# Moving the router mean and router weight products from the first attention group into the weight-preparation phase, on PSUM bank 3

A Trainium2 kernel in raw Bass, reviewed for correctness before it was run.

## The reference

~~~python
import numpy as np
import jax
import jax.numpy as jnp
def _softmax(x, axis=-1):
    return jax.nn.softmax(x, axis=axis)
def _gelu(x):
    return jax.nn.gelu(x, approximate=True)
def _silu(x):
    return jax.nn.silu(x)
def _sigmoid(x):
    return jax.nn.sigmoid(x)
def _layernorm(x, axis=-1, eps=1e-05):
    m = jnp.mean(x, axis=axis, keepdims=True)
    v = jnp.var(x, axis=axis, keepdims=True)
    return (x - m) / jnp.sqrt(v + eps)
def _scatter_add(tgt, idx, src, axis=0):
    return tgt.at[idx].add(src)
def _segment_sum(src, seg, n):
    return jax.ops.segment_sum(src, seg, n)
kernel_name = 'mk_lm_tower_d1_tok_ids1024_r4_c0cdb6'
def setup_inputs(seed: int=0):
    np.random.seed(seed)
    _w = jnp.asarray
    def _rec_inputs():
        import jax
        import jax.numpy as jnp
        _rk = jax.random.key(seed)
        x = jax.random.randint(jax.random.fold_in(_rk, 1), (4, 1024), 0, 12564, jnp.int32)
        return x
    x = _rec_inputs()
    def _L0_tok_setup():
        import jax, jax.numpy as jnp
        import numpy as np
        VOCAB = 50257
        D_MODEL = 256
        N_BASES = 4
        B, S = (8, 2048)
        key = jax.random.key(seed)
        k1, k2, k3, k4 = jax.random.split(key, 4)
        x = jax.random.randint(k1, (B, S), 0, VOCAB, dtype=jnp.int32).astype(jnp.int64)
        coeff_weight = jax.random.normal(k2, (VOCAB, N_BASES), dtype=jnp.float32)
        base_embed_weight = jax.random.normal(k3, (N_BASES, D_MODEL), dtype=jnp.float32)
        lang_bias = jax.random.normal(k4, (N_BASES, D_MODEL), dtype=jnp.float32)
        return {'x': x, 'lang_id': 2, 'coeff_weight': coeff_weight, 'base_embed_weight': base_embed_weight, 'lang_bias': lang_bias}
    _L0_tok_all = _L0_tok_setup()
    _L0_tok_in = {k: v for k, v in _L0_tok_all.items() if k in ('coeff_weight', 'base_embed_weight', 'lang_bias')}
    del _L0_tok_all
    def _L0_attn_setup():
        import jax, jax.numpy as jnp
        import numpy as np
        import math
        B, S, D, H = (4, 512, 256, 16)
        DK = D // H
        key = jax.random.key(seed)
        ks = jax.random.split(key, 5)
        scale = 1.0 / math.sqrt(D)
        return {'x': jax.random.normal(ks[0], (B, S, D), dtype=jnp.float32), 'Wv': jax.random.normal(ks[1], (D, D), dtype=jnp.float32) * scale, 'bv': jax.random.normal(ks[2], (D,), dtype=jnp.float32) * scale, 'Wo': jax.random.normal(ks[3], (D, D), dtype=jnp.float32) * scale, 'bo': jax.random.normal(ks[4], (D,), dtype=jnp.float32) * scale}
    _L0_attn_all = _L0_attn_setup()
    _L0_attn_in = {k: v for k, v in _L0_attn_all.items() if k in ('Wv', 'bv', 'Wo', 'bo')}
    del _L0_attn_all
    def _L0_ffn_setup():
        import jax, jax.numpy as jnp
        import numpy as np
        NUM_EXPERTS = 8
        TOP_K = 2
        MOE_DIM = 512
        def _moe_forward(x, moe_router, moe_w13, moe_w2):
            b, s, d = x.shape
            x_flat = x.reshape(b * s, d)
            router_logits = jnp.einsum('td,de->te', x_flat, moe_router)
            topk_logits, topk_idx = jax.lax.top_k(router_logits, TOP_K)
            topk_weights = jax.nn.softmax(topk_logits, axis=-1).astype(x.dtype)
            tokens = x_flat.shape[0]
            expert_ids = topk_idx.reshape(tokens * TOP_K)
            dispatch_weights = topk_weights.reshape(tokens * TOP_K)
            sort_idx = jnp.argsort(expert_ids, axis=0)
            token_ids = jnp.arange(tokens * TOP_K, dtype=jnp.int32) // TOP_K
            token_ids_sort = token_ids[sort_idx]
            x_sort = x_flat[token_ids_sort]
            w_sort = dispatch_weights[sort_idx].astype(x_flat.dtype)
            group_sizes = jnp.bincount(expert_ids, length=NUM_EXPERTS).astype(jnp.int32)
            w13_out = jax.lax.ragged_dot(x_sort, moe_w13, group_sizes)
            gate, up = jnp.split(w13_out, [MOE_DIM], axis=-1)
            hidden = jax.nn.silu(gate) * up
            out_dispatch = jax.lax.ragged_dot(hidden, moe_w2, group_sizes)
            out_flat = jnp.zeros_like(x_flat).at[token_ids_sort].add(out_dispatch * w_sort[:, None], mode='drop')
            return out_flat.reshape(b, s, d)
        key = jax.random.key(seed)
        k1, k2, k3, k4 = jax.random.split(key, 4)
        B, S, D = (4, 512, 256)
        x = jax.random.normal(k1, (B, S, D), dtype=jnp.float32)
        moe_router = jax.random.normal(k2, (D, NUM_EXPERTS), dtype=jnp.float32) * 0.02
        moe_w13 = jax.random.normal(k3, (NUM_EXPERTS, D, 2 * MOE_DIM), dtype=jnp.float32) * 0.02
        moe_w2 = jax.random.normal(k4, (NUM_EXPERTS, MOE_DIM, D), dtype=jnp.float32) * 0.02
        return {'x': x, 'moe_router': moe_router, 'moe_w13': moe_w13, 'moe_w2': moe_w2}
    _L0_ffn_all = _L0_ffn_setup()
    _L0_ffn_in = {k: v for k, v in _L0_ffn_all.items() if k in ('moe_router', 'moe_w13', 'moe_w2')}
    del _L0_ffn_all
    return {'x': x, 'L0_tok_coeff_weight': _L0_tok_in['coeff_weight'], 'L0_tok_base_embed_weight': _L0_tok_in['base_embed_weight'], 'L0_tok_lang_bias': _L0_tok_in['lang_bias'], 'L0_attn_Wv': _L0_attn_in['Wv'], 'L0_attn_bv': _L0_attn_in['bv'], 'L0_attn_Wo': _L0_attn_in['Wo'], 'L0_attn_bo': _L0_attn_in['bo'], 'L0_ffn_moe_router': _L0_ffn_in['moe_router'], 'L0_ffn_moe_w13': _L0_ffn_in['moe_w13'], 'L0_ffn_moe_w2': _L0_ffn_in['moe_w2']}
def reference(x, L0_tok_coeff_weight, L0_tok_base_embed_weight, L0_tok_lang_bias, L0_attn_Wv, L0_attn_bv, L0_attn_Wo, L0_attn_bo, L0_ffn_moe_router, L0_ffn_moe_w13, L0_ffn_moe_w2):
    import jax
    import jax.numpy as jnp
    def _L0_tok_ref(x, lang_id, coeff_weight, base_embed_weight, lang_bias):
        import jax, jax.numpy as jnp
        import numpy as np
        VOCAB = 50257
        D_MODEL = 256
        N_BASES = 4
        B, S = (8, 2048)
        coeff = jax.nn.softmax(coeff_weight[x], axis=-1)
        bases = base_embed_weight + lang_bias
        scale = jnp.sqrt(jnp.asarray(bases.shape[1], dtype=bases.dtype))
        out = jnp.einsum('bsn,nd->bsd', coeff, bases) * scale
        out = out + lang_bias[lang_id] * 0.1
        return out
    def _L0_attn_ref(x, Wv, bv, Wo, bo):
        import jax, jax.numpy as jnp
        import numpy as np
        import math
        B, S, D, H = (4, 512, 256, 16)
        DK = D // H
        b, s, d = x.shape
        h, dk = (H, DK)
        p = jnp.einsum('bsd,ed->bse', x, Wv) + bv
        p = p.reshape(b, s, h, dk).transpose(0, 2, 1, 3)
        q = k = v = p
        scores = jnp.einsum('bhqd,bhkd->bhqk', q, k) / math.sqrt(dk)
        attn = jax.nn.softmax(scores, axis=-1)
        out = jnp.einsum('bhqk,bhkd->bhqd', attn, v)
        out = out.reshape(b, s, h * dk)
        return jnp.einsum('bsd,ed->bse', out, Wo) + bo
    def _L0_ffn_ref(x, moe_router, moe_w13, moe_w2):
        import jax, jax.numpy as jnp
        import numpy as np
        NUM_EXPERTS = 8
        TOP_K = 2
        MOE_DIM = 512
        def _moe_forward(x, moe_router, moe_w13, moe_w2):
            b, s, d = x.shape
            x_flat = x.reshape(b * s, d)
            router_logits = jnp.einsum('td,de->te', x_flat, moe_router)
            topk_logits, topk_idx = jax.lax.top_k(router_logits, TOP_K)
            topk_weights = jax.nn.softmax(topk_logits, axis=-1).astype(x.dtype)
            tokens = x_flat.shape[0]
            expert_ids = topk_idx.reshape(tokens * TOP_K)
            dispatch_weights = topk_weights.reshape(tokens * TOP_K)
            sort_idx = jnp.argsort(expert_ids, axis=0)
            token_ids = jnp.arange(tokens * TOP_K, dtype=jnp.int32) // TOP_K
            token_ids_sort = token_ids[sort_idx]
            x_sort = x_flat[token_ids_sort]
            w_sort = dispatch_weights[sort_idx].astype(x_flat.dtype)
            group_sizes = jnp.bincount(expert_ids, length=NUM_EXPERTS).astype(jnp.int32)
            w13_out = jax.lax.ragged_dot(x_sort, moe_w13, group_sizes)
            gate, up = jnp.split(w13_out, [MOE_DIM], axis=-1)
            hidden = jax.nn.silu(gate) * up
            out_dispatch = jax.lax.ragged_dot(hidden, moe_w2, group_sizes)
            out_flat = jnp.zeros_like(x_flat).at[token_ids_sort].add(out_dispatch * w_sort[:, None], mode='drop')
            return out_flat.reshape(b, s, d)
        return _moe_forward(x, moe_router, moe_w13, moe_w2)
    h = _L0_tok_ref(x, 2, L0_tok_coeff_weight, L0_tok_base_embed_weight, L0_tok_lang_bias)
    h = h + _L0_attn_ref(_layernorm(h, axis=-1), L0_attn_Wv, L0_attn_bv, L0_attn_Wo, L0_attn_bo)
    h = h + _L0_ffn_ref(_layernorm(h, axis=-1), L0_ffn_moe_router, L0_ffn_moe_w13, L0_ffn_moe_w2)
    return h
_drawn_inputs = setup_inputs
def setup_inputs(seed=0):
    import zlib
    import numpy as np
    out = dict(_drawn_inputs(seed))
    spreads = {}
    factors = {'L0_attn_bv': 8.0,
     'L0_attn_bo': 8.0,
     'L0_ffn_moe_router': 8.0,
     'L0_ffn_moe_w13': 8.0,
     'L0_ffn_moe_w2': 8.0}
    for name, (base, spread) in spreads.items():
        noise = np.random.default_rng([zlib.crc32(name.encode()), seed]).standard_normal(out[name].shape)
        drawn = base * np.exp(spread * noise) if base else spread * noise
        out[name] = jnp.asarray(drawn.astype(out[name].dtype))
    for name, factor in factors.items():
        out[name] = (out[name] * factor).astype(out[name].dtype)
    return out
~~~

## The kernel before

This version passed the check below.

Parts that the change does not touch are left out, as marked.

~~~python
import math
from contextlib import ExitStack
import concourse.bass as bass
from concourse import mybir
F32 = mybir.dt.float32
BF16 = mybir.dt.bfloat16
F16 = mybir.dt.float16
I32 = mybir.dt.int32
U32 = mybir.dt.uint32
ALU = mybir.AluOpType
ACT = mybir.ActivationFunctionType
X = mybir.AxisListType.X
ds = bass.ds
P = 128
NBATCH, S, D = 4, 1024, 256
T = NBATCH * S
NT = T // P
KT = S // P
H = 16
DK = D // H
NB = 4
NA = NB + 1
E, FF = 8, 512
PART = 32
NSPLIT = 6
HG = H // 4
XR0 = 64
XC0 = XR0 + NA
XROWS = XC0 + NB
QROWS = XROWS + NA * NA
ONE_PAIR = 0x3F803F80
NJ = D // DK
NR = S // NJ
ETILES = 2 * T // P + E
ECOLS = ETILES + 2
USUAL = ETILES - 4
SAFE = 40.0
XW = D + 2
DE = D + E
SLOTS = T // P
TROWS = 3 * P
FREE = 2
XBUF = 4
WIDE, BUFS, RING = 3, 2, 4
EARLY = 3
GROUPS = NBATCH * HG
GITEMS = 4 * 2 * KT
GQUADS = GITEMS // 4
ITEMS = GROUPS * GITEMS
UNITS = -(-ITEMS // WIDE)
EPS = 1e-5
ROOM = 11000
EXPERTS_ROOM = 7200
TINY = 1e-30
# ... lines 55 to 81 left out
def attention(g, ins, out, sem, tmp, early, late, initial):
    PS, w13, w2 = g.PS, ins["w13"], ins["w2"]
    wo_s = g.shared[:, EARLY * 4 * D + RING * WIDE * 512:].rearrange("p (c d) -> p c d", c=2)
    base_s, lb_s, cst_s = early("base_s", [NB, D]), early("lb_s", [NB, D]), early("cst_s", [NB, D])
    bt, bc, msum = g.bt_ext[:, 0:D], early("bc", [NB, D]), early("msum", [NB, 2])
    wvT_s, bc_bc = early("wvT_s", [P, 2, D]), early("bc_bc", [P, 2, NB, NB])
    m5T, bv_s = early("m5T", [P, 2, NA]), early("bv_s", [P, 2])
# ... lines 89 to 111 left out
    u1, u2 = tmp("u1", [P, 512], BF16), tmp("u2", [P, 512], BF16)
    ures, rc = tmp("ures", [P, 512]), tmp("rc", [P, 2, E])
    first_rows = tmp.room[:, 0:XBUF * XW]
    assert tmp.at >= XBUF * XW
# ... lines 116 to 121 left out
    z, z_blk = tmp("z", [P, 2, 4, NJ // 2, NB]), tmp("z_blk", [P, 2, 2, P])
    h1s, xn, rows = tmp("h1s", [P, 2, 2, DE]), tmp("xn", [P, 2, D]), tmp("rows", [P, 2, 2, XW], I32)
    rows_h, rows_f = rows[:].bitcast(F16), rows[:].bitcast(F32)
    top, top_i, top_f = tmp("top", [P, 2, 8]), tmp("top_i", [P, 2, 8], U32), tmp("top_f", [P, 2, 2])
# ... lines 126 to 132 left out
    WB = 3
# ... lines 134 to 147 left out
    tile_hot = z_blk[:].rearrange("p g k r -> p (g k r)")[:, 0:4 * ECOLS].rearrange("p (k t) -> p k t", k=4)
    u_mm, u_read, u_step, qf_ready = sem("u_mm"), sem("u_read"), sem("u_step"), sem("qf_ready")
    scores_ready, exp_done, summed = sem("scores_ready"), sem("exp_done"), sem("a_summed")
    acc_copied = sem("acc_copied")
# ... lines 152 to 160 left out
    wo_in, blank_in, ex_in = sem("wo_in"), sem("blank_in"), sem("ex_in")
    router_mm, router_copied = sem("router_mm"), sem("router_copied")
    blk_ready, pair_mm, pair_copied = sem("blk_ready"), sem("pair_mm"), sem("pair_copied")
    near_ready, near_mm = sem("near_ready"), sem("near_mm")
# ... lines 165 to 167 left out
    ACC, UB = 6, 7
    LAST = GROUPS - 1
    BC, BCT, PROD, M5T, KMOV, MMASK = range(1, 7)
    ZT, TRI, TOT = 256, 288, 288 + 2 * E
# ... lines 172 to 178 left out
    BESIDE = W13 + EARLY
# ... lines 180 to 196 left out
    def sync(sp):
# ... lines 198 to 211 left out
        def weights_and_keys():
# ... lines 213 to 218 left out
            sp.dma_start(wvT_s[:], ins["wvT"].rearrange("(c p) e -> p c e", p=P)).then_inc(wv_in, 16)
            sp.dma_start(g.rt_s[:], ins["router"].rearrange("(c p) e -> p c e", p=P)).then_inc(later_in, 16)
            sp.dma_start(g.bo_col[:], ins["bo_col"]).then_inc(later_in, 16)
            sp.dma_start(g.bo_s[:], ins["bo"]).then_inc(later_in, 16)
            sp.dma_start(g.woT_s[:, :, 0:D], ins["woT"].rearrange("(c p) e -> p c e", p=P)).then_inc(later_in, 16)
            sp.dma_start(wo_s, ins["wo"].rearrange("(c p) d -> p c d", p=P)).then_inc(wo_in, 16)
            sp.wait_ge(kr_ready, 2)
            for n in range(NA):
# ... lines 227 to 229 left out
            sp.dma_start(g.kr_rows, kr[XR0:XC0, :]).then_inc(kr_saved, 16)
            sp.wait_ge(router_copied, 3)
            sp.dma_start(g.resid[XC0:XROWS, :], g.bt_ext[:]).then_inc(ex_in, 16)
        def heads_of_batches():
            sp.wait_ge(heads_ready, 1)
# ... lines 235 to 262 left out
    def tensor(pe):
        def query_product(grp, half):
            n, b, hg = 2 * grp + half, grp // HG, grp % HG
            if n >= 1:
                pe.wait_ge(u_read, n)
            if initial and half == 0 and grp == 1:
                pe.wait_ge(pair_copied, KT // 2)
# ... lines 270 to 301 left out
        def fold(grp):
            pe.wait_ge(acc_copied, grp + 1)
            pe.wait_ge(u_read, min(2 * grp + 4, 2 * GROUPS))
            if grp >= 1:
                pe.wait_ge(rank_read, grp)
# ... lines 307 to 310 left out
            if batch is not None:
                pe.wait_ge(xT_copied, 2 * batch + 2)
            batch = preparing(grp, 2)
            if batch is not None:
                pe.wait_ge(own_read, batch + 1)
            for i in range(4):
                last = pe.matmul(PS[:, UB, 64 * i:64 * i + 64], acc_s[:, P * i:P * i + P],
                                 g.fold_sel[:], start=True, stop=True)
            last.then_inc(folded, 1)
        def turn(grp):
            pe.wait_ge(fold_read, grp + 1)
            for kk in range(2):
                last = pe.transpose(PS[0:NR, UB, ZT + P * kk:ZT + P * kk + P],
                                    z[:, grp % 2, 2 * kk:2 * kk + 2].rearrange("p h j n -> p (h j n)"), g.ident[:])
            last.then_inc(z_turned, 1)
        def tile_rows(grp, kk):
            t = tile_of(grp, kk)
            if initial and grp == 0:
                pe.wait_ge(ex_in, 16)
                pe.wait_ge(heads_ready, 1)
                pe.wait_ge(router_copied, 5)
            if initial and grp == HG:
                pe.wait_ge(heads_in, 16 * (NBATCH - 1))
            if kk == 0:
                pe.wait_ge(z_placed, grp + 1)
            else:
                pe.wait_ge(h_copied, 2 * grp + 1)
            pe.matmul(PS[:, UB, 0:DE], g.xT[0:XROWS, P * t:P * t + P], g.resid[:], start=True, stop=False)
            pe.matmul(PS[:, UB, 0:DE], z_blk[:, grp % 2, kk, :], g.pair[:, t % KT, :], start=False, stop=True).then_inc(h_mm, 1)
        def last_residuals():
            for kk in range(2):
                t = tile_of(LAST, kk)
                pe.matmul(PS[:, kk, 0:DE], g.xT[0:XROWS, P * t:P * t + P], g.resid[:], start=True, stop=False)
        def last_rows():
            pe.wait_ge(z_placed, LAST + 1)
            for kk in range(2):
                t = tile_of(LAST, kk)
                pe.matmul(PS[:, kk, 0:DE], z_blk[:, LAST % 2, kk, :], g.pair[:, t % KT, :], start=False, stop=True).then_inc(h_mm, 1)
        def slot_table():
            pe.wait_ge(hot_ready, 1)
            for k in range(4):
                pe.matmul(PS[:, 0, 0:ECOLS], row_hot[:, k, :], tile_hot[:, k, :], start=k == 0, stop=False)
            pe.wait_ge(table_copied, 1)
            pe.matmul(PS[:, 0, 0:ECOLS], table_f[:], g.ident[:, 0:ECOLS], start=False, stop=True).then_inc(table_turned, 1)
        def rank(grp):
            pe.wait_ge(chosen_ready, grp + 1)
            pe.wait_ge(u_read, min(2 * grp + 6, 2 * GROUPS))
            batch = preparing(grp + 1, 1)
            if batch is not None:
                pe.wait_ge(xT_copied, 2 * batch + 1)
            batch = preparing(grp + 1, 2)
            if batch is not None:
                pe.wait_ge(xq_copied, batch + 1)
            if initial and grp + 1 == GROUPS - HG:
                pe.wait_ge(flag_set, 1)
            pick = chosen[:].rearrange("p t e -> p (t e)")
            pe.matmul(PS[:, UB, TRI:TRI + 2 * E], g.tri_b[:], pick, start=True, stop=True)
            pe.matmul(PS[:, UB, TOT:TOT + 2 * E], g.ones_b[:], pick, start=True, stop=True).then_inc(rank_mm, 1)
        def pair_product(k):
            pe.wait_ge(blk_ready, k + 1)
            if k >= 1:
                pe.wait_ge(pair_copied, k)
            if k == KT // 2:
                pe.wait_ge(u_read, 4)
            for c in range(2):
                last = pe.matmul(PS[:, UB, 0:DE], m_blk[:, k % 2, c].rearrange("p h j n -> p (h j n)"),
                                 g.woT_s[:, c, :], start=c == 0, stop=c == 1)
            last.then_inc(pair_mm, 1)
        def router_mean():
            pe.wait_ge(later_in, 64)
            pe.wait_ge(u_read, 2)
            for c in range(2):
                last = pe.matmul(PS[:, UB, 0:E], g.ones[:], g.rt_s[:, c, :], start=c == 0, stop=c == 1)
            last.then_inc(router_mm, 1)
        def router_products():
            pe.wait_ge(wo_in, 16)
            pe.wait_ge(router_copied, 1)
            for c in range(2):
                for k in range(2):
                    pe.matmul(PS[:, UB, 16 + E * c:16 + E * c + E], wo_s[:, k, P * c:P * c + P], rc[:, k, :],
                              start=k == 0, stop=k == 1)
            for k in range(2):
                last = pe.matmul(PS[0:NB, UB, 48:48 + E], g.bcT[:, k, :], rc[:, k, :], start=k == 0, stop=k == 1)
            last.then_inc(router_mm, 1)
        def bias_rows():
            pe.wait_ge(router_copied, 4)
            for c in range(2):
                pe.matmul(PS[0:H, UB, 64:64 + DE], g.m_rep[:, :, NB], g.woT_s[:, c, :], start=c == 0, stop=False)
            pe.matmul(PS[0:H, UB, 64:64 + D], g.ones[0:1, 0:H], g.bo_s[:], start=False, stop=False)
            for c in range(2):
                last = pe.matmul(PS[0:H, UB, 64 + D:64 + DE], bo_wide[:, c, :], rc[:, c, :], start=False, stop=c == 1)
            last.then_inc(router_mm, 1)
        def turn_tokens(batch, half, bank):
            pe.wait_ge(xtok_ready, batch + 1)
            for t in range(4):
                last = pe.transpose(PS[0:QROWS, bank, P * t:P * t + P], xtok[:, 4 * half + t, :], g.ident[:])
            last.then_inc(xT_mm, 1)
        def turn_keys(batch, bank):
            pe.wait_ge(ak_ready, batch + 1)
            for t in range(KT):
                last = pe.transpose(PS[:, bank, :].bitcast(BF16)[:, P * t:P * t + P],
                                    ak_rep[:, t].rearrange("p k r -> p (k r)"), g.identb[:])
            last.then_inc(ak_mm, 1)
        def own_scores(batch, bank):
            pe.wait_ge(xT_copied, 2 * batch + 2)
            for c in range(2):
                last = pe.matmul(PS[PART * c:PART * c + H, bank, :], kq[XR0:QROWS, :],
                                 g.xT[XR0:QROWS, S * batch + 512 * c:S * batch + 512 * c + 512], start=True, stop=True)
            last.then_inc(own_mm, 1)
        def weights_and_keys():
            pe.wait_ge(dve_out, BC)
            for c in range(2):
                last = pe.transpose(PS[:, 0, NB * c:NB * c + NB], bc[:, P * c:P * c + P], g.ident[0:NB, 0:NB])
            last.then_inc(pe_step, 1)
            pe.wait_ge(dve_out, BCT)
            pe.wait_ge(wv_in, 16)
            for c in range(2):
                for k in range(2):
                    last = pe.matmul(PS[:, 1, NB * c:NB * c + NB], wvT_s[:, k, P * c:P * c + P], g.bcT[:, k, :],
                                     start=k == 0, stop=k == 1)
            last.then_inc(pe_step, 1)
            pe.wait_ge(dve_out, PROD)
            for k in range(2):
                last = pe.matmul(PS[:, 3, 0:NB * NB], g.ones[:], bc_bc[:, k].rearrange("p m n -> p (m n)"),
                                 start=k == 0, stop=k == 1)
            last.then_inc(pe_step, 1)
            pe.wait_ge(dve_out, KMOV)
            for k in range(2):
                last = pe.matmul(PS[XR0:XC0, 4, :], m5T[:, k, :], kmov[:, k].rearrange("p h r -> p (h r)"),
                                 start=k == 0, stop=k == 1)
            last.then_inc(pe_step, 1)
            for k in range(2):
                last = pe.matmul(PS[0:PART, 6, :], m5_rows[:, k, :], kmov[:, k].rearrange("p h r -> p (h r)"),
                                 start=k == 0, stop=k == 1)
            last.then_inc(pe_step, 1)
            pe.wait_ge(dve_out, MMASK)
            for k in range(2):
                last = pe.matmul(PS[:, 5, 0:H * NA], mod_sel[:], mmask[:, k].rearrange("p h n -> p (h n)"),
                                 start=k == 0, stop=k == 1)
            last.then_inc(pe_step, 1)
        def warm(bank, count):
            for _ in range(count):
                pe.matmul(PS[:, bank, :], g.xq[XR0:P, 0:P], g.xq[XR0:P, 0:512], start=True, stop=True)
        def worst_own():
            pe.wait_ge(all_ready, 1)
            pe.transpose(PS[0:1, UB, 0:H], all_own[:], g.ident[0:H, 0:H]).then_inc(all_mm, 1)
        def after(quad):
            grp, at = quad // GQUADS, quad % GQUADS
            if initial and grp == 0:
                if at == 0:
                    router_mean()
                if at == 1:
                    router_products()
                if at == 3:
                    bias_rows()
                    pe.wait_ge(router_copied, 5)
                if at in (4, 5, 6, 7):
                    pair_product(at - 4)
                if at in (11, 12, 13, 14):
                    pair_product(at - 7)
            f = first_gap(grp)
            second = f + 4 if grp == LAST else f + 6
            if grp >= 1:
                if at == f:
                    fold(grp - 1)
                if at == f + 1:
                    turn(grp - 1)
                if at in (f + 3, second):
                    tile_rows(grp - 1, int(at == second))
            if at in (f + 7, f + 9) and 1 <= grp < GROUPS - 1:
                query_product(grp + 1, int(at == f + 9))
            if at in (8, 10) and grp == 0:
                query_product(1, int(at == 10))
            ready = max(12, f + 10)
            if at == ready and preparing(grp, 1):
                pe.wait_ge(u_read, 2 * grp + 4)
                turn_tokens(preparing(grp, 1), 0, UB)
            if at == ready and preparing(grp, 2):
                pe.wait_ge(u_read, 2 * grp + 4)
                turn_keys(preparing(grp, 2), UB)
            if at == ready and initial and grp == GROUPS - HG:
                pe.wait_ge(u_read, 2 * grp + 4)
                worst_own()
            if at == (10 if grp == LAST else 14) and grp >= 1:
                rank(grp - 1)
            if at == 15 and preparing(grp, 1):
                pe.wait_ge(rank_read, grp)
                turn_tokens(preparing(grp, 1), 1, UB)
            if at == 15 and preparing(grp, 2):
                pe.wait_ge(rank_read, grp)
                own_scores(preparing(grp, 2), UB)
        def first_gap(grp):
            return next(at for at in (1, 2, 3) if gap_follows(GQUADS * grp + at))
        def gap_follows(quad):
            return quad % 3 == 2
        if initial:
            weights_and_keys()
            pe.wait_ge(xq_set, 1)
            warm(UB, 12)
            turn_tokens(0, 0, 0)
            turn_tokens(0, 1, 1)
            turn_keys(0, 2)
            pe.wait_ge(kq_in, 16 * NA)
            pe.wait_ge(kr_copied, 1)
            own_scores(0, 4)
            warm(UB, 5)
        query_product(0, 0)
        if initial:
            warm(ACC, 4)
        query_product(0, 1)
        if initial:
            warm(ACC, 2)
        for u in range(BUFS - 1):
            scores(u)
        if initial:
            warm(ACC, 6)
        quad, waiting = 0, None
        for u in range(UNITS):
            if u + BUFS - 1 < UNITS:
                scores(u + BUFS - 1)
            if waiting is not None:
                after(waiting)
                waiting = None
            while 4 * quad + 3 < WIDE * u and 4 * quad + 3 < ITEMS:
                sums(quad)
                if gap_follows(quad) and quad % GQUADS != GQUADS - 1:
                    waiting = quad
                else:
                    after(quad)
                quad += 1
        if waiting is not None:
            after(waiting)
        while quad < ITEMS // 4:
            sums(quad)
            after(quad)
            quad += 1
        last_residuals()
        fold(LAST)
        warm(4, 2)
        turn(LAST)
        warm(4, 4)
        last_rows()
        warm(4, 6)
        rank(LAST)
        pe.wait_ge(pos_ready, GROUPS)
        warm(4, 11)
        slot_table()
        warm(4, 8)
        pe.wait_ge(near_ready, 1)
        pe.matmul(PS[0:1, 5, 0:1], near_p[:], g.ones[:, 0:1], start=True, stop=True).then_inc(near_mm, 1)
        for n in range(18):
            pe.matmul(PS[:, 0, :], g.ones_b[:], g.ak[:, 0:512], start=True, stop=True)
    def gpsimd(pool):
        def low(n):
            pool.wait_ge(w_hi, n + 1)
            pool.tensor_tensor(pieces[n][2], raw(n), pieces[n][1], ALU.subtract).then_inc(w_lo, 1)
        def note(grp):
            pool.wait_ge(pos_ready, grp + 1)
            for k in range(2):
                for kk in range(2):
                    pool.indirect_dma_start(g.slots, bass.IndirectOffsetOnAxis(
                        pos_i[:, grp % 2, 2 * k + kk:2 * k + kk + 1].bitcast(U32), 0),
                        g.pair_no[:, tile_of(grp, kk), k:k + 1], None,
                        bounds_check=TROWS * P - 1, oob_is_err=True).then_inc(noted[grp % 2], 16)
        def gather(batch):
            for t in range(KT * batch, KT * batch + KT):
                pool.indirect_dma_start(g.cw[:, t, :], None, ins["coeff"],
                                        bass.IndirectOffsetOnAxis(g.xi[:, t:t + 1].bitcast(U32), 0)).then_inc(gathered[batch], 16)
        def values(batch):
            pool.wait_ge(xtok_ready, batch + 1)
            for c in range(2):
                last = pool.tensor_copy(g.va[:, KT * batch:KT * batch + KT, c, 8 * c:8 * c + NA], xa)
            last.then_inc(va_ready, 1)
        def constants():
            step = Chain(pool, pool_step)
            own_head = g.xT[0:H, 0:S]
            step(pool.memset(g.xT[0:XR0, 0:S], 0.0))
            step(pool.memset(own_head, 1.0))
            step(pool.affine_select(own_head, own_head, [[1, S]], ALU.is_ge, 0.0, 0, -NR))
            pool.affine_select(own_head, own_head, [[-1, S]], ALU.is_ge, 0.0, NR - 1, NR).then_inc(heads_ready, 1)
            step(pool.memset(g.fold_sel[:], 0.0))
            picks = g.fold_sel[:].rearrange("p (c s r) -> p c s r", c=2, s=4)
            step(pool.affine_select(picks, picks, [[-8, 2], [-32, 4], [-1, 8]], ALU.not_equal, 1.0, 0, 1))
            step(pool.affine_select(tri_f[:], g.ones[:], [[1, P]], ALU.is_gt, 0.0, 0, -1))
            step(pool.tensor_copy(g.tri_b[:], tri_f[:]))
            step(pool.memset(g.ones_b[:], 1.0))
# ... lines 597 to 701 left out
    def vector(dve):
        link = Chain(dve, dve_step)
        def query_features(grp, half):
# ... lines 705 to 707 left out
            dve.wait_ge(u_step, 2 * n + 1)
            dve.scalar_tensor_tensor(ures[:], u1[:], g.part_c[:, 0:1], PS[:, UB, :], ALU.mult, ALU.add).then_inc(u_read, 1)
            dve.wait_ge(u_read, n + 1)
            dve.tensor_copy(u2[:], ures[:]).then_inc(u_step, 1)
            dve.wait_ge(u_step, 2 * n + 2)
# ... lines 713 to 736 left out
        def copy_rows(grp, kk):
            dve.wait_ge(h_mm, 2 * grp + kk + 1)
            if kk == 0 and grp >= 2:
                dve.wait_ge(h_stored[grp % 2], 16 * (grp // 2))
            dve.tensor_copy(h1s[:, grp % 2, kk, :], PS[:, kk if grp == LAST else UB, 0:DE]).then_inc(h_copied, 1)
        def choose(grp):
            logit = h1s[:, grp % 2, :, D:DE]
            dve.wait_ge(h_copied, 2 * grp + 2)
            for kk in range(2):
# ... lines 746 to 943 left out
            dve.tensor_scalar(g.flag[:], worst[:, 1:2], -1.0, 1.0, ALU.mult, ALU.add).then_inc(flag_set, 1)
        def weights_and_keys():
            def give(instruction):
                instruction.then_inc(dve_out, 1)
            dve.memset(g.krb[:], 0.0)
            dve.memset(g.ones[:], 1.0)
            dve.memset(xtok[:, :, 0:XR0], 0.0)
            dve.wait_ge(const_ready, 1)
            link(dve.tensor_scalar(g.ident[:], mod_i[:], float(P), None, ALU.is_equal))
            link(dve.tensor_copy(g.identb[:], g.ident[:]))
            dve.wait_ge(const_ready, 2)
            link(dve.tensor_scalar(head_i[:], head_i[:], 4, None, ALU.logical_shift_right))
            link(dve.tensor_scalar(head_mask[:], head_i[:], 0.0, None, ALU.is_equal))
            dve.memset(g.va[:], 0.0).then_inc(va_zeroed, 1)
            dve.wait_ge(small_in, 16 * 7)
            link(dve.tensor_tensor(base_s[:], base_s[:], lb_s[:], ALU.add))
            link(dve.tensor_scalar(cst_s[:], cst_s[:], 0.1, None, ALU.mult))
            link(dve.scalar_tensor_tensor(bt, base_s[:], float(D) ** 0.5, cst_s[:], ALU.mult, ALU.add))
            link(dve.reduce_sum(msum[:, 0:1], bt, X))
            link(dve.tensor_scalar(msum[:, 1:2], msum[:, 0:1], -1.0 / D, None, ALU.mult))
            give(dve.tensor_scalar(bc[:], bt, msum[:, 1:2], None, ALU.add))
            dve.memset(kq[XR0:QROWS, :], 0.0).then_inc(kr_ready, 1)
            dve.memset(rep[:], 0.0)
            dve.memset(m5_rows[:], 0.0)
            dve.wait_ge(pe_step, 1)
            give(dve.tensor_copy(g.bcT[:], PS[:, 0, 0:2 * NB].rearrange("p (c n) -> p c n", c=2)))
            dve.wait_ge(dve_out, BCT)
            give(dve.tensor_tensor(bc_bc[:], g.bcT[:].unsqueeze(3).to_broadcast([P, 2, NB, NB]),
                                   g.bcT[:].unsqueeze(2).to_broadcast([P, 2, NB, NB]), ALU.mult))
            dve.memset(g.xq[:].bitcast(U32), ONE_PAIR).then_inc(xq_set, 1)
            dve.wait_ge(pe_step, 2)
            dve.tensor_copy(m5T[:, :, NB:NA], bv_s[:].unsqueeze(2))
            give(dve.tensor_copy(m5T[:, :, 0:NB], PS[:, 1, 0:2 * NB].rearrange("p (c n) -> p c n", c=2)))
            dve.wait_ge(dve_out, M5T)
            link(dve.tensor_scalar(rep[:, :, 0:NSPLIT * NA].rearrange("p c (s n) -> p c s n", n=NA),
                                   m5T[:].unsqueeze(2).to_broadcast([P, 2, NSPLIT, NA]), 1.0 / DK ** 0.5, None, ALU.mult))
            dve.tensor_copy(m5_rows[:, :, 0:NSPLIT * NA].rearrange("p c (s n) -> p c s n", n=NA),
                            m5T[:].unsqueeze(2).to_broadcast([P, 2, NSPLIT, NA]))
            for c in range(2):
                last = dve.tensor_tensor(kmov[:, c], rep[:, c].unsqueeze(1).to_broadcast([P, H, PART]),
                                         head_mask[:, c].unsqueeze(2).to_broadcast([P, H, PART]), ALU.mult)
            give(last)
            for c in range(2):
                dve.tensor_tensor(mmask[:, c], m5T[:, c].unsqueeze(1).to_broadcast([P, H, NA]),
                                  head_mask[:, c].unsqueeze(2).to_broadcast([P, H, NA]), ALU.mult)
            link(dve.tensor_scalar(mod_i[:], mod_i[:], DK - 1, None, ALU.bitwise_and))
            give(dve.tensor_scalar(mod_sel[:], mod_i[:], 0.0, None, ALU.is_equal))
            dve.wait_ge(pe_step, 3)
            link(dve.tensor_scalar(g.vb[:], PS[:, 3, 0:NB * NB], 1.0 / D, None, ALU.mult))
            dve.memset(ak_one[:, :, NSPLIT * NA:PART], 0.0)
            dve.wait_ge(const_ready, 3)
            dve.tensor_copy(g.row_no[:], g.iota_p[:])
            link(dve.tensor_scalar(g.iota_p[:], g.iota_p[:], PART - 1, None, ALU.bitwise_and))
            link(dve.tensor_copy(g.part_r[:], g.iota_p[:]))
            for col, lowest in ((0, 3 * NA), (1, 5 * NA)):
                dve.tensor_scalar(g.part_c[:, col:col + 1], g.part_r[:], float(lowest), -1.0, ALU.is_ge, ALU.mult)
            dve.memset(g.pat[:], 0.0).then_inc(dve_step, 1)
            link.n += 1
            dve.wait_ge(dve_step, link.n)
            ones_at = g.pat[:].rearrange("p (h r) -> p h r", h=H)[:, :, 0:NSPLIT * NA]
            ones_at = ones_at.rearrange("p h (s n) -> p h s n", n=NA)[:, :, :, NB]
            dve.tensor_copy(ones_at, g.ident[0:H, 0:H].unsqueeze(2).to_broadcast([H, H, NSPLIT]))
            for c in range(2):
                dve.tensor_copy(g.j_mask[:, c].rearrange("p (q j) -> p q j", q=2),
                                head_mask[:, c].rearrange("p (j q) -> p q j", q=2))
            dve.wait_ge(pe_step, 4)
            dve.tensor_copy(kn[XR0:XC0], PS[XR0:XC0, 4, :].rearrange("p (h r) -> p r h", h=H)[:, 0:NA]).then_inc(kr_ready, 1)
            tokens_shifted(0)
            dve.tensor_copy(kr[XR0:XC0, :], PS[XR0:XC0, 4, :]).then_inc(kr_copied, 1)
            tokens_varied(0)
            tokens_normal(0)
            tokens_split(0)
            dve.wait_ge(pe_step, 5)
            k_rows = PS[0:PART, 6, :]
            link(dve.tensor_copy(k1[:], k_rows))
            link(dve.scalar_tensor_tensor(kres[:], k1[:], g.part_c[0:PART, 0:1], k_rows, ALU.mult, ALU.add))
            link(dve.tensor_copy(k2[:], kres[:]))
            dve.scalar_tensor_tensor(g.krb[0:PART, 0, :], k2[:], g.part_c[0:PART, 1:2], kres[:], ALU.mult, ALU.add)
            own_top(0, 4)
            shift_rows(0)
            dve.wait_ge(pe_step, 6)
            dve.tensor_copy(g.m_rep[:].rearrange("p h n -> p (h n)"), PS[:, 5, 0:H * NA])
        def pair_blocks(k):
            for c in range(2):
                last = dve.tensor_tensor(m_blk[:, k % 2, c], g.m_rep[:, 2 * k:2 * k + 2, 0:NB].unsqueeze(2).to_broadcast([P, 2, NJ, NB]),
                                         g.j_mask[:, c].unsqueeze(1).unsqueeze(3).to_broadcast([P, 2, NJ, NB]), ALU.mult)
            last.then_inc(blk_ready, 1)
        def pair_out(k):
            dve.wait_ge(pair_mm, k + 1)
            dve.tensor_copy(g.pair[:, k, :], PS[:, UB, 0:DE]).then_inc(pair_copied, 1)
        def router_out():
            dve.wait_ge(later_in, 64)
            dve.wait_ge(router_mm, 1)
            dve.scalar_tensor_tensor(rc[:], PS[:, UB, 0:E].unsqueeze(1).to_broadcast([P, 2, E]), -1.0 / D, g.rt_s[:],
                                     ALU.mult, ALU.add).then_inc(router_copied, 1)
            dve.wait_ge(router_mm, 2)
            dve.tensor_copy(g.bt_ext[:, D:DE], PS[0:NB, UB, 48:48 + E]).then_inc(router_copied, 1)
            dve.tensor_copy(g.woT_s[:, :, D:DE], PS[:, UB, 16:16 + 2 * E].rearrange("p (c e) -> p c e", c=2)).then_inc(router_copied, 1)
            dve.tensor_copy(bo_wide[:], g.bo_col[:].unsqueeze(2).to_broadcast([P, 2, H])).then_inc(router_copied, 1)
            dve.wait_ge(router_mm, 3)
            dve.tensor_copy(g.resid[0:H, :], PS[0:H, UB, 64:64 + DE]).then_inc(router_copied, 1)
        def pairs_first():
            pair_blocks(0)
            pair_blocks(1)
            router_out()
            for k in range(KT // 2):
                pair_out(k)
                pair_blocks(k + 2)
        def pairs_last():
            for k in range(KT // 2, KT):
                pair_out(k)
                if k + 2 < KT:
                    pair_blocks(k + 2)
        if initial:
            weights_and_keys()
        query_features(0, 0)
        query_features(0, 1)
        if initial:
            dve.scalar_tensor_tensor(g.krb[0:PART, 1, :], k2[:], g.part_c[0:PART, 1:2], kres[:], ALU.mult, ALU.add)
            dve.memset(g.resid[:], 0.0)
            pairs_first()
        for grp in range(GROUPS):
            if preparing(grp - 1, 1):
                tokens_out(preparing(grp - 1, 1), 1)
            if preparing(grp - 1, 2):
                own_top(preparing(grp - 1, 2), UB)
            if grp == (1 if initial else 0):
                if initial:
                    dve.wait_ge(consts_ready, 1)
                link(dve.tensor_copy(run[:, 0, 0, :], g.expert_base[:]))
            if grp >= 2:
                normalise(grp - 2)
            if grp >= 1:
                fold_out(grp - 1)
            if grp >= 2:
                normal_rows(grp - 2)
            if grp == 1:
                dve.wait_ge(blk_zeroed, 1)
            if grp >= 1:
                place_blocks(grp - 1)
            if grp >= 2:
                places_out(grp - 2)
            if grp >= 1:
                copy_rows(grp - 1, 0)
            if grp == LAST:
                rows_cleared()
            if preparing(grp, 0):
                tokens_shifted(preparing(grp, 0))
            if preparing(grp, 1):
                tokens_normal(preparing(grp, 1))
            if preparing(grp, 2):
                tokens_split(preparing(grp, 2))
            if preparing(grp, 3):
                shift_rows(preparing(grp, 3))
            if initial and grp == GROUPS - HG:
                worst_ready()
            if grp >= 1:
                copy_rows(grp - 1, 1)
            if grp + 1 < GROUPS:
                query_features(grp + 1, 0)
            crowded = preparing(grp, 1) or preparing(grp, 2)
            if grp >= 1 and not crowded:
                choose(grp - 1)
            if grp + 1 < GROUPS:
                query_features(grp + 1, 1)
            if grp >= 1 and crowded:
                choose(grp - 1)
            if initial and grp == 0:
                pairs_last()
            if grp >= 2:
                weigh(grp - 2)
            if grp == LAST:
                normalise(grp - 1)
                normal_rows(grp - 1)
                rank_read_out(grp - 1)
# ... lines 1119 to 1151 left out
def row_maxima(g, sem, tmp):
    PS = g.PS
# ... lines 1154 to 1234 left out
def experts(g, out, sem, tmp, lows_left):
    PS = g.PS
# ... lines 1237 to 1250 left out
    YB, HTB = (6, 7), 0
# ... lines 1252 to 1421 left out
def tower(nc, ins, out):
    with ExitStack() as whole:
        def held(name, shape, dt=F32):
            return whole.enter_context(nc.sbuf_tensor(name, shape, dt))
        made = {}
        def sem(name):
            if name not in made:
                made[name] = whole.enter_context(nc.semaphore(name))
            return made[name]
        g = Parts()
        g.PS = whole.enter_context(nc.psum_tensor("PS", [P, 8, 512], F32))
        g.xrows = nc.dram_tensor("xrows", (T, XW), I32, kind="Internal").ap()
        g.kr_rows = nc.dram_tensor("kr_rows", (NA, H * PART), F32, kind="Internal").ap()
        g.slots = nc.dram_tensor("slots", (TROWS * P, 1), I32, kind="Internal").ap()
# ... lines 1436 to 1439 left out
        g.tri_b, g.ones_b = held("tri_b", [P, P], BF16), held("ones_b", [P, P], BF16)
        g.ones = held("ones", [P, P])
        g.iota_i, g.iota_r = held("iota_i", [P, P], I32), held("iota_r", [P, P])
        g.spare_row, g.blank = held("spare_row", [P, ECOLS]), held("blank", [P, P], I32)
# ... lines 1444 to 1451 left out
        g.ring = g.shared[:, EARLY * 4 * D:EARLY * 4 * D + RING * WIDE * 512]
        g.pair, g.resid = held("pair", [P, KT, DE]), held("resid", [XROWS, DE])
        g.xT = held("xT", [QROWS, T])
        g.woT_s, g.bt_ext, g.bcT = held("woT_s", [P, 2, DE]), held("bt_ext", [NB, DE]), held("bcT", [P, 2, NB])
        g.rt_s, g.bo_col, g.bo_s = held("rt_s", [P, 2, E]), held("bo_col_s", [P, 2]), held("bo_s", [1, D])
        g.m_rep, g.j_mask = held("m_rep", [P, H, NA]), held("j_mask", [P, 2, NJ])
        g.krb, g.pat, g.xq = held("krb", [P, 2, H * PART], BF16), held("pat", [H, H * PART], BF16), held("xq", [P, T], BF16)
# ... lines 1459 to 1512 left out
def kernel(**inputs):
# ... lines 1514 to 1535 left out
    ins = {name: nc.dram_tensor(name, a.shape, mb.dt.from_np(a.dtype), kind="ExternalInput").ap()
           for name, a in arrays.items()}
    out = nc.dram_tensor("out", (T + 2 * P, D), F32, kind="ExternalOutput").ap()
# ... lines 1539 to 1542 left out
~~~

## The change

The router's centring and its products with Wo and the base rows used to run on the update bank UB between the first quads of scores, where they delayed the pair products. This version issues them at the end of `weights_and_keys`, into spare columns of bank 3. Vector evacuates them in two steps, `router_mean_out` and `router_products_out`, while tokens and keys are still being prepared. The bias rows then start at quad 0, and a wait on `router_copied` keeps the scores off bank 3 until it has been read.

~~~diff
--- before.py
+++ after.py
@@ -377,21 +377,20 @@
                                  g.woT_s[:, c, :], start=c == 0, stop=c == 1)
             last.then_inc(pair_mm, 1)
         def router_mean():
             pe.wait_ge(later_in, 64)
-            pe.wait_ge(u_read, 2)
             for c in range(2):
-                last = pe.matmul(PS[:, UB, 0:E], g.ones[:], g.rt_s[:, c, :], start=c == 0, stop=c == 1)
+                last = pe.matmul(PS[:, 3, 16:16 + E], g.ones[:], g.rt_s[:, c, :], start=c == 0, stop=c == 1)
             last.then_inc(router_mm, 1)
         def router_products():
             pe.wait_ge(wo_in, 16)
             pe.wait_ge(router_copied, 1)
             for c in range(2):
                 for k in range(2):
-                    pe.matmul(PS[:, UB, 16 + E * c:16 + E * c + E], wo_s[:, k, P * c:P * c + P], rc[:, k, :],
+                    pe.matmul(PS[:, 3, 64 + E * c:64 + E * c + E], wo_s[:, k, P * c:P * c + P], rc[:, k, :],
                               start=k == 0, stop=k == 1)
             for k in range(2):
-                last = pe.matmul(PS[0:NB, UB, 48:48 + E], g.bcT[:, k, :], rc[:, k, :], start=k == 0, stop=k == 1)
+                last = pe.matmul(PS[0:NB, 3, 96:96 + E], g.bcT[:, k, :], rc[:, k, :], start=k == 0, stop=k == 1)
             last.then_inc(router_mm, 1)
         def bias_rows():
             pe.wait_ge(router_copied, 4)
             for c in range(2):
@@ -447,8 +446,10 @@
             for k in range(2):
                 last = pe.matmul(PS[:, 5, 0:H * NA], mod_sel[:], mmask[:, k].rearrange("p h n -> p (h n)"),
                                  start=k == 0, stop=k == 1)
             last.then_inc(pe_step, 1)
+            router_mean()
+            router_products()
         def warm(bank, count):
             for _ in range(count):
                 pe.matmul(PS[:, bank, :], g.xq[XR0:P, 0:P], g.xq[XR0:P, 0:512], start=True, stop=True)
         def worst_own():
@@ -457,13 +458,11 @@
         def after(quad):
             grp, at = quad // GQUADS, quad % GQUADS
             if initial and grp == 0:
                 if at == 0:
-                    router_mean()
-                if at == 1:
-                    router_products()
+                    pe.wait_ge(u_read, 2)
+                    bias_rows()
                 if at == 3:
-                    bias_rows()
                     pe.wait_ge(router_copied, 5)
                 if at in (4, 5, 6, 7):
                     pair_product(at - 4)
                 if at in (11, 12, 13, 14):
@@ -519,8 +518,9 @@
             warm(ACC, 4)
         query_product(0, 1)
         if initial:
             warm(ACC, 2)
+            pe.wait_ge(router_copied, 3)
         for u in range(BUFS - 1):
             scores(u)
         if initial:
             warm(ACC, 6)
@@ -1010,8 +1010,9 @@
             dve.tensor_copy(kn[XR0:XC0], PS[XR0:XC0, 4, :].rearrange("p (h r) -> p r h", h=H)[:, 0:NA]).then_inc(kr_ready, 1)
             tokens_shifted(0)
             dve.tensor_copy(kr[XR0:XC0, :], PS[XR0:XC0, 4, :]).then_inc(kr_copied, 1)
             tokens_varied(0)
+            router_mean_out()
             tokens_normal(0)
             tokens_split(0)
             dve.wait_ge(pe_step, 5)
             k_rows = PS[0:PART, 6, :]
@@ -1022,31 +1023,34 @@
             own_top(0, 4)
             shift_rows(0)
             dve.wait_ge(pe_step, 6)
             dve.tensor_copy(g.m_rep[:].rearrange("p h n -> p (h n)"), PS[:, 5, 0:H * NA])
+            router_products_out()
         def pair_blocks(k):
             for c in range(2):
                 last = dve.tensor_tensor(m_blk[:, k % 2, c], g.m_rep[:, 2 * k:2 * k + 2, 0:NB].unsqueeze(2).to_broadcast([P, 2, NJ, NB]),
                                          g.j_mask[:, c].unsqueeze(1).unsqueeze(3).to_broadcast([P, 2, NJ, NB]), ALU.mult)
             last.then_inc(blk_ready, 1)
         def pair_out(k):
             dve.wait_ge(pair_mm, k + 1)
             dve.tensor_copy(g.pair[:, k, :], PS[:, UB, 0:DE]).then_inc(pair_copied, 1)
-        def router_out():
+        def router_mean_out():
             dve.wait_ge(later_in, 64)
             dve.wait_ge(router_mm, 1)
-            dve.scalar_tensor_tensor(rc[:], PS[:, UB, 0:E].unsqueeze(1).to_broadcast([P, 2, E]), -1.0 / D, g.rt_s[:],
+            dve.scalar_tensor_tensor(rc[:], PS[:, 3, 16:16 + E].unsqueeze(1).to_broadcast([P, 2, E]), -1.0 / D, g.rt_s[:],
                                      ALU.mult, ALU.add).then_inc(router_copied, 1)
+        def router_products_out():
             dve.wait_ge(router_mm, 2)
-            dve.tensor_copy(g.bt_ext[:, D:DE], PS[0:NB, UB, 48:48 + E]).then_inc(router_copied, 1)
-            dve.tensor_copy(g.woT_s[:, :, D:DE], PS[:, UB, 16:16 + 2 * E].rearrange("p (c e) -> p c e", c=2)).then_inc(router_copied, 1)
+            dve.tensor_copy(g.bt_ext[:, D:DE], PS[0:NB, 3, 96:96 + E]).then_inc(router_copied, 1)
+            dve.tensor_copy(g.woT_s[:, :, D:DE], PS[:, 3, 64:64 + 2 * E].rearrange("p (c e) -> p c e", c=2)).then_inc(router_copied, 1)
             dve.tensor_copy(bo_wide[:], g.bo_col[:].unsqueeze(2).to_broadcast([P, 2, H])).then_inc(router_copied, 1)
+        def bias_rows_out():
             dve.wait_ge(router_mm, 3)
             dve.tensor_copy(g.resid[0:H, :], PS[0:H, UB, 64:64 + DE]).then_inc(router_copied, 1)
         def pairs_first():
             pair_blocks(0)
             pair_blocks(1)
-            router_out()
+            bias_rows_out()
             for k in range(KT // 2):
                 pair_out(k)
                 pair_blocks(k + 2)
         def pairs_last():
~~~

## The check

The check is the build for the chip, then a run in the instruction-level simulator with its race detector on. The run must end, and the outputs must be finite and agree with the reference within bounds. The ways it can end:

A. it passes
B. a data race: two accesses to the same memory (SBUF, PSUM or DRAM) that nothing orders, a PSUM bank conflict among them
C. a semaphore race: a wait that different increments can meet, or an increment or clear that is not ordered with a wait and can change what the wait sees
D. deadlock or hang: instructions wait on each other for ever, whether the build finds the cycle, the simulator stops, or the run times out
E. NaN or inf turns up in an output or on the way
F. wrong values: finite, but they differ from the reference by more than the check allows
G. a read of memory that was never written or still holds another tile's data, or an access out of bounds
H. the build refuses the kernel: no space, an operand or instruction that the hardware rules do not allow, or a check of the builder such as low-precision accumulation
I. the chip stops the program with an error

## The review, before the run

**Semaphore counts.** `router_mm` still takes three increments and `router_copied` five: rc, bt_ext, woT_s, bo_wide, resid. All five come from Vector in program order. `bias_rows` waits for 4, and the pair products wait for 5. The counts are unchanged; what moved is when the values are reached.

**Deadlock.** Tensor now waits in `router_products` for `router_copied` 1 before it reaches `turn_tokens`. Vector gives that increment after `tokens_varied(0)` and needs only `later_in` 64 and `router_mm` 1. `own_top(0, 4)` follows on both sides, and Tensor gives `pe_step` 6 before `router_mean`. The `later_in` and `wo_in` DMAs are issued before Sync waits on `kr_ready`. No cycle is visible.

**UB.** `bias_rows` at quad 0 is preceded by `pe.wait_ge(u_read, 2)`, so both first query products have been read. `pair_product` still follows `router_copied` 5. `m_rep` is copied before increments 2 to 4 in Vector order, so it is ready for `bias_rows`. Safe.

**Bank 3, later uses.** Columns 16:24, 64:80 and 96:104 are disjoint. `router_products` waits for the mean to be read. The new `pe.wait_ge(router_copied, 3)` stands before the first `scores`. Safe.

**Bank 3, first use.** Vector reads `PS[:, 3, 0:NB * NB]` into `g.vb` after it has given MMASK. Tensor's last Vector wait before `router_mean` is `dve_out` MMASK, then `later_in` 64. Neither covers the vb read. Tensor may therefore write columns 16:24 of bank 3 while Vector reads columns 0:16. The Trainium skill's page "PSUM — Partial Sum Buffer" says engines must be kept apart by bank and quadrant, and that disjoint columns do not help. Two fp32 matmuls on bank 5 probably keep them apart in time, but no semaphore does.

**resid, the least trusted place.** Sync runs `sp.wait_ge(router_copied, 3)` and then `sp.dma_start(g.resid[XC0:XROWS, :], g.bt_ext[:])`, which writes rows 69 to 72. Vector runs `dve.memset(g.resid[:], 0.0)` over all 73 rows, after `query_features(0, 1)` and just before `pairs_first()`.

In the old version, `router_out` sat inside `pairs_first`. Increment 3 therefore followed the memset on Vector, and the wait in Sync ordered memset before DMA without naming it.

Now increment 3 comes from `router_products_out` at the end of `weights_and_keys`, ahead of both `query_features` calls and the memset. Sync is released early. The memset signals nothing that Sync waits for, and Vector does not wait for `ex_in`. The two writes to rows 69 to 72 are unordered.

The likely timing is also the bad one. Two query-feature passes over 512 columns take several microseconds, about as long as a DMA or longer, so the memset probably erases rows that have already landed. `tile_rows` waits for `ex_in` and `router_copied` 5, and it would multiply by zeroed base rows. Without a race detector this would be finite, wrong values. With one, the write-write overlap should be reported first.

**Other writes.** `resid[0:H]` is written by `bias_rows_out` after the memset on the same engine; in the old version its wait for `router_mm` 3 also covered the memset, and now it does not. `woT_s[:, :, D:DE]` and `bt_ext[:, D:DE]` are disjoint from the earlier DMA and Vector writes. The matmul shapes, dtypes and start/stop flags are unchanged apart from bank and columns.

**Numerics.** The arithmetic is identical.

Chances: A 4%, B 88%, C 1%, D 2%, E 0.5%, F 3%, G 1%, H 0.5%, I 0%.

Forecast: B

## The result

The version failed with a data race.

~~~text
PsumBankConflict: PSUM bank conflict (core 0): PE WRITE(PS) and the earlier DVE READ(PS) both use PSUM bank 3, partitions 0-31, and nothing orders them: the earlier instruction is DVE instruction #31 and engine PE is only synchronized with DVE instructions through #30. Two engines may not access one 2048-byte PSUM bank within the same 32-partition quadrant at the same time, reads included and whether or not their bytes overlap (here partitions 0-127 on DVE and 0-127 on PE): the bank is one single-ported RAM per partition and the hardware does not arbitrate. On trn2 the NEFF runs to completion and NRT reports TRAINIUM_NC_ERROR_TYPE_PSUM_COLLISION (NRT_EXEC_COMPLETED_WITH_ERR, code 1004), a colliding read can return corrupted data and a colliding Activation or DVE write is mostly dropped; measured for every pairing of a PE write, an Activation read or write and a DVE read or write in one block, clean across quadrants and across banks. Order the two with a semaphore wait, or put them on different banks. (neuron-cc's scheduler fences such pairs, in a pass concourse does not run; Tile serializes the accesses to each PSUM bank.)
Prior Instruction I-4708 : DVE TensorScalarPtr wait:S[w_pe_step]>=3 out=[dt.float32@vb_set:[[16, 128], [1, 16]]] in=[dt.float32@PS_set+1536:[[4096, 128], [1, 16]], 0.00390625] op0=AluOpType.mult reverse0=False op1=AluOpType.bypass reverse1=False apply_transpose=False is_tensor_scalar_addr=False is_scalar_tensor_tensor=False is_tensor_tensor_scan=False negate_second_output=False  update:S[p_dve_step]++1
Current Instruction I-12359 :  PE Matmult wait:S[later_in]>=64 out=[dt.float32@PS_set+1552:[[4096, 128], [1, 8]]] in=[dt.float32@rt_s_set:[[16, 128], [1, 8]], dt.float32@ones_set:[[128, 128], [1, 128]]] start_tensor_calc=True stop_tensor_calc=False tile_size=(128, 128) tile_position=(0, 0) 
~~~

## The repair

A later version passed the same check. Against the failing version:

~~~diff
--- before.py
+++ after.py
@@ -372,18 +372,19 @@
                 pe.wait_ge(pair_copied, k)
             if k == KT // 2:
                 pe.wait_ge(u_read, 4)
             for c in range(2):
                 last = pe.matmul(PS[:, UB, 0:DE], m_blk[:, k % 2, c].rearrange("p h j n -> p (h j n)"),
                                  g.woT_s[:, c, :], start=c == 0, stop=c == 1)
             last.then_inc(pair_mm, 1)
         def router_mean():
             pe.wait_ge(later_in, 64)
+            pe.wait_ge(kr_ready, 2)
             for c in range(2):
                 last = pe.matmul(PS[:, 3, 16:16 + E], g.ones[:], g.rt_s[:, c, :], start=c == 0, stop=c == 1)
             last.then_inc(router_mm, 1)
         def router_products():
             pe.wait_ge(wo_in, 16)
             pe.wait_ge(router_copied, 1)
             for c in range(2):
                 for k in range(2):
                     pe.matmul(PS[:, 3, 64 + E * c:64 + E * c + E], wo_s[:, k, P * c:P * c + P], rc[:, k, :],
@@ -958,18 +959,19 @@
             dve.wait_ge(small_in, 16 * 7)
             link(dve.tensor_tensor(base_s[:], base_s[:], lb_s[:], ALU.add))
             link(dve.tensor_scalar(cst_s[:], cst_s[:], 0.1, None, ALU.mult))
             link(dve.scalar_tensor_tensor(bt, base_s[:], float(D) ** 0.5, cst_s[:], ALU.mult, ALU.add))
             link(dve.reduce_sum(msum[:, 0:1], bt, X))
             link(dve.tensor_scalar(msum[:, 1:2], msum[:, 0:1], -1.0 / D, None, ALU.mult))
             give(dve.tensor_scalar(bc[:], bt, msum[:, 1:2], None, ALU.add))
             dve.memset(kq[XR0:QROWS, :], 0.0).then_inc(kr_ready, 1)
             dve.memset(rep[:], 0.0)
+            dve.memset(g.resid[:], 0.0)
             dve.memset(m5_rows[:], 0.0)
             dve.wait_ge(pe_step, 1)
             give(dve.tensor_copy(g.bcT[:], PS[:, 0, 0:2 * NB].rearrange("p (c n) -> p c n", c=2)))
             dve.wait_ge(dve_out, BCT)
             give(dve.tensor_tensor(bc_bc[:], g.bcT[:].unsqueeze(3).to_broadcast([P, 2, NB, NB]),
                                    g.bcT[:].unsqueeze(2).to_broadcast([P, 2, NB, NB]), ALU.mult))
             dve.memset(g.xq[:].bitcast(U32), ONE_PAIR).then_inc(xq_set, 1)
             dve.wait_ge(pe_step, 2)
             dve.tensor_copy(m5T[:, :, NB:NA], bv_s[:].unsqueeze(2))
@@ -1058,19 +1060,18 @@
                 pair_out(k)
                 if k + 2 < KT:
                     pair_blocks(k + 2)
         if initial:
             weights_and_keys()
         query_features(0, 0)
         query_features(0, 1)
         if initial:
             dve.scalar_tensor_tensor(g.krb[0:PART, 1, :], k2[:], g.part_c[0:PART, 1:2], kres[:], ALU.mult, ALU.add)
-            dve.memset(g.resid[:], 0.0)
             pairs_first()
         for grp in range(GROUPS):
             if preparing(grp - 1, 1):
                 tokens_out(preparing(grp - 1, 1), 1)
             if preparing(grp - 1, 2):
                 own_top(preparing(grp - 1, 2), UB)
             if grp == (1 if initial else 0):
                 if initial:
                     dve.wait_ge(consts_ready, 1)
~~~

## Which parts matter

Each of these was run through the same check:

- only the part of the repair at lines 381 to 381 (from `for c in range(2):`) of the failing version: failed with a data race ("RaceCondition: Single-core race (core 0) / WRITE(resid) without proper synchronization with prior op WRITE(resid) that updates ex_in to 16, but this WRITE only waited on ex_in >= 0. The prior op is SDMA packets on HWDGE queue of SP (qSPDynamicHW) engines 0,1,2,3 (#20 on engine 0). / Prior Instruction I-75 :  SP DMACopy wait:S[router_copied]>=3 out=[dt.float32@resid_set+18216:[[264, 4], [1, 264]]] in=[dt.float32@bt_ext_set:[[264, 4], [1, 264]]] queue=qSPDynamicHW mode=Copy oob_is_err=True cce_op=AluOpType.bypass single_packet=False ant_dge_precooked=False")
- only the part of the repair at lines 967 to 967 (from `dve.memset(m5_rows[:], 0.0)`) of the failing version: failed with a data race, as before
- only the part of the repair at lines 1067 to 1067 (from `dve.memset(g.resid[:], 0.0)`) of the failing version: failed with a data race, as before
- the repair without its part at lines 381 to 381 (from `for c in range(2):`) of the failing version: failed with a data race, as before
- the repair without its part at lines 967 to 967 (from `dve.memset(m5_rows[:], 0.0)`) of the failing version: read memory that it had not written, or went out of bounds ("RuntimeError: Attempt to read data for sbuf tensor resid (id: 30) accessed memory that's partially uninitialized")
- the repair without its part at lines 1067 to 1067 (from `dve.memset(g.resid[:], 0.0)`) of the failing version: failed with a data race ("RaceCondition: Single-core race (core 0) / WRITE(resid) without proper synchronization with prior op WRITE(resid) that updates ex_in to 16, but this WRITE only waited on ex_in >= 0. The prior op is SDMA packets on HWDGE queue of SP (qSPDynamicHW) engines 0,1,2,3 (#20 on engine 0). / Prior Instruction I-75 :  SP DMACopy wait:S[router_copied]>=3 out=[dt.float32@resid_set+18216:[[264, 4], [1, 264]]] in=[dt.float32@bt_ext_set:[[264, 4], [1, 264]]] queue=qSPDynamicHW mode=Copy oob_is_err=True cce_op=AluOpType.bypass single_packet=False ant_dge_precooked=False")

## Why

The check stops first on PSUM bank 3. In Vector's `weights_and_keys` the order is `give(dve.tensor_scalar(mod_sel[:], ...))`, then `dve.wait_ge(pe_step, 3)`, then `link(dve.tensor_scalar(g.vb[:], PS[:, 3, 0:NB * NB], ...))`. The give that brings `dve_out` to `MMASK` therefore comes just before the read of bank 3.

On Tensor, `weights_and_keys` waits for `dve_out` at `MMASK`, issues the two `mod_sel` matmuls into bank 5, and calls `router_mean()`. The only wait there is `pe.wait_ge(later_in, 64)`, which counts DMAs. Its matmul then writes `PS[:, 3, 16:16 + E]`.

So Tensor knows Vector only as far as the instruction that gave `MMASK`. That fits the message: the earlier access is DVE instruction #31, and PE is synchronized "through #30". The addresses agree. The read is at `PS_set+1536`, which is 3 * 512, for 16 columns. The write is at `PS_set+1552`, 16 columns further, for 8. No bytes overlap, but both cover partitions 0-127 of one bank, and the rule is per bank and quadrant. Before the change, the router mean went to `UB` behind `u_read`, so this pair did not exist.

The change holds a second, independent race. Sync waits `router_copied` 3 and then writes `g.resid[XC0:XROWS, :]` by DMA. Vector clears all of `g.resid` after `query_features(0, 1)`. In the old version, increment 3 came from `router_out` inside `pairs_first`, after the memset. In the new version it comes from `router_products_out`, at the end of `weights_and_keys` and ahead of the memset. Nothing orders the two writes.

The runs separate the parts.

- `pe.wait_ge(kr_ready, 2)` alone removes the bank conflict and uncovers the `resid` race. That message has a DMA at `resid_set+18216`, which is 69 * 264, row `XC0`, and a later write that "only waited on ex_in >= 0".
- The repair without that wait fails as before.
- The repair without removing the late memset fails on the same `resid` race.
- The repair without the early memset fails with a read of `resid` that is partly uninitialized. The visible writers besides the memset fill only rows 0:16 and 69:73, while `tile_rows` contracts over all 73.

All three parts are needed. The last two are one move of the memset.

The wait is a real ordering. In the code shown, `kr_ready` reaches 2 with the copy to `kn`, which follows the `vb` read on Vector. In the Vector code shown, that copy needs nothing later from Tensor than `pe_step` 4, which Tensor gives before it reaches `router_mean`, and the repaired version ran to its end, so no cycle arises. The memset now precedes the copies that raise `router_copied` to 3, so Sync's existing wait covers it, and `bias_rows_out` still writes rows 0:16 afterwards. Both are cures and not mere silencing of the check.

The evidence does not settle whether the bank accesses would meet in time, or whether the memset would in fact land after the DMA on a chip. The detector reports missing order, and no run measured timing.

## On a chip

It could do harm on the chip: the PSUM page says that two engines on one bank and quadrant at the same moment raise `PSUM_COLLISION` with status 1004 and that colliding reads mostly return wrong data, so `vb` could be wrong. By the code, the `resid` race could leave rows 69 to 72 zeroed. Whether either overlap would happen in real timing was not run.

## The review in hindsight

The forecast letter is right, and both races are named with their lines. The deciding step for the reported fault was "Tensor's last Vector wait before `router_mean` is `dve_out` MMASK, then `later_in` 64. Neither covers the vb read."; the tool's message says the same in instruction numbers. The `resid` analysis was confirmed by the run with the `kr_ready` wait alone, down to the missing wait on `ex_in`.

The weak point is the ranking. `resid` was called the least trusted place, while the bank conflict was softened by "Two fp32 matmuls on bank 5 probably keep them apart in time", though that sentence rightly goes on "but no semaphore does". The words "the write-write overlap should be reported first" can be read as before any wrong values; read as the first of the two races, they did not hold. A detector that reports missing order does not weigh likely timing. The bank pair also comes earlier in the code: `router_mean` must finish before `router_copied` can reach 1, and the DMA to `resid` waits for 3. The claim that the memset "probably erases" landed rows rests on a timing estimate that no run tested on a chip; the tool's message does list the DMA as the prior write.

## What to carry to other kernels

When work moves earlier or to another PSUM bank, list every read and write of that bank and quadrant by another engine, earlier and later, and find the wait that covers the access itself; a wait on an instruction just before the access does not, and disjoint columns do not help. When a semaphore increment moves, go through every waiter on that count and ask what else the old place ordered, such as a memset that used to precede it. After one race is closed, check again, because the detector stops at the first.
